# A change to a kernel

A Trainium2 kernel in Tile. Each change is traced through the code before it is run; then its result is given, and at the end why.

## The inputs

From the reference program:

~~~python
kernel_name = 'mk_recurrent_d1_jaxref_r4_6bab86'
~~~

The reference program's inputs, by name, type and shape:

~~~text
L0_attn_x: float32 [2, 2048, 256]
L0_attn_in_proj_w: float32 [1024, 256]
L0_attn_conv_w: float32 [512, 4]
L0_attn_conv_b: float32 [512]
L0_attn_x_proj_w: float32 [48, 512]
L0_attn_dt_proj_w: float32 [512, 16]
L0_attn_dt_proj_b: float32 [512]
L0_attn_A_log: float32 [512, 16]
L0_attn_D: float32 [512]
L0_attn_out_proj_w: float32 [256, 512]
L0_attn_mlp_w1: float32 [1024, 256]
L0_attn_mlp_w2: float32 [256, 1024]
L0_ffn_gate_w: float32 [256, 8]
L0_ffn_gate_b: float32 [8]
L0_ffn_w1: float32 [8, 256, 1024]
L0_ffn_b1: float32 [8, 1024]
L0_ffn_w2: float32 [8, 1024, 256]
L0_ffn_b2: float32 [8, 256]
~~~

## The kernel

This version passes the check below. Parts that the changes do not touch are left out, as marked.

~~~python
from contextlib import ExitStack
import concourse.bass as bass
import concourse.tile as tile
from concourse import mybir
from concourse.bass import ts
from concourse.masks import make_identity
from concourse._compat import with_exitstack
F32 = mybir.dt.float32
AF = mybir.ActivationFunctionType
ALU = mybir.AluOpType
AX = mybir.AxisListType
NB, L, DM = 2, 2048, 256
DI, DS, DR, KC = 512, 16, 16, 4
NE, FF, TOPK = 8, 1024, 2
NT = NB * L
P = 128
T = 512
NBLK = NT // T
CPB = L // T
J = T // P
KM = DM // P
ND = DI // P
NH = FF // P
NI = NT // P
TS = 256
JS = TS // P
NTILE = (NT * TOPK + NE * (TS - 1)) // TS
NSLOT = NTILE * TS
NCEIL = NT // TS
LN_EPS = 1e-05
RMS_EPS = 1.1920929e-07
C_CONVW = 0
C_CONVB = C_CONVW + ND * KC
C_DTB = C_CONVB + ND
C_D = C_DTB + ND
C_ALOG = C_D + ND
NPAR = C_ALOG + ND * DS
@with_exitstack
def kernel_body(
    ctx: ExitStack,
# ... lines 41 to 47 stand in the diff
    out_wT: bass.AP,
    mlp_w1T: bass.AP,
    mlp_w2T: bass.AP,
    gate_w: bass.AP,
    gate_b: bass.AP,
    w1: bass.AP,
    w2: bass.AP,
    b1: bass.AP,
    b2: bass.AP,
    out: bass.AP,
):
    nc = tc.nc
    PSUM = bass.MemoryType.PSUM
# ... lines 61 to 70 stand in the diff
    dram = ctx.enter_context(tc.tile_pool(name="dram", bufs=2, space=DRAM))
    spill = ctx.enter_context(tc.tile_pool(name="spill", bufs=1, space=DRAM))
# ... lines 73 to 128 stand in the diff
    xnd = [spill.tile([P, J, DM], F32, tag=f"xnd{b}", name=f"xnd{b}") for b in range(NBLK)]
    xrd = [spill.tile([P, KM, T], F32, tag=f"xrd{b}", name=f"xrd{b}") for b in range(NBLK)]
    x1d = [spill.tile([P, J, DM], F32, tag=f"x1d{b}", name=f"x1d{b}") for b in range(NBLK)]
    xs_d = spill.tile([NSLOT, DM], F32, tag="xs_d", name="xs_d")
    ys_d = spill.tile([NSLOT, DM], F32, tag="ys_d", name="ys_d")
    def newton(y, v, tmp, n):
        for _ in range(n):
            nc.vector.tensor_mul(tmp, y, y)
            nc.vector.tensor_mul(tmp, tmp, v)
            nc.vector.tensor_scalar(tmp, tmp, -0.5, 1.5, ALU.mult, ALU.add)
            nc.vector.tensor_mul(y, y, tmp)
    def rsqrt(y, v, tmp):
        nc.scalar.activation(y, v, AF.Ln)
        nc.scalar.activation(y, y, AF.Exp, scale=-0.5)
        newton(y, v, tmp, 1)
    I32 = mybir.dt.int32
    def rsqrt_by_bits(y, v, tmp):
        nc.vector.tensor_single_scalar(
            tmp.bitcast(I32), v.bitcast(I32), 1, ALU.logical_shift_right
        )
        nc.vector.tensor_scalar(
            y.bitcast(I32), tmp.bitcast(I32), -1, 0x5F3759DF, ALU.mult, ALU.add
# ... lines 151 to 159 stand in the diff
            for j in range(J):
# ... lines 161 to 175 stand in the diff
            nc.vector.tensor_scalar(
                xn[:, j, :], xt[:, j, :], mv[:, i, 0:1], rstd[:, i : i + 1],
# ... lines 178 to 209 stand in the diff
        def cols(name, n, dt=F32):
            return small.tile([P, n], dt, tag=name, name=name, bufs=1)
        sh = [P, NI, NE]
# ... lines 213 to 219 stand in the diff
        fore = cols("fore", NE)
        nc.gpsimd.iota(
            fore, pattern=[[-1, NE]], base=NE, channel_multiplier=0,
            allow_small_or_imprecise_dtypes=True,
        )
        top = [cols(f"top{k}", NI) for k in range(TOPK)]
        pr = tmp3("pr")
        for k in range(TOPK):
            left = lg
            if k:
                left = tmp3("left")
                nc.vector.scalar_tensor_tensor(left, sel[0], -3e38, lg, ALU.mult, ALU.add)
            nc.vector.tensor_reduce(top[k], left, AX.X, ALU.max)
            nc.vector.tensor_tensor(
                sel[k], left, top[k].unsqueeze(2).to_broadcast(sh), ALU.is_equal
            )
            nc.vector.tensor_tensor(
                sel[k], sel[k], fore.unsqueeze(1).to_broadcast(sh), ALU.mult
            )
            first = cols(f"first{k}", NI)
            nc.vector.tensor_reduce(first, sel[k], AX.X, ALU.max)
            nc.vector.tensor_tensor(
                sel[k], sel[k], first.unsqueeze(2).to_broadcast(sh), ALU.is_equal
            )
        nc.vector.tensor_tensor(
            pr, lg, top[0].unsqueeze(2).to_broadcast(sh), ALU.subtract
# ... lines 246 to 272 left out
        pt = ps_h.tile([P, NE, NI], F32, tag="h", name="ptotal")
# ... lines 274 to 319 left out
    class Later:
        now = 0
        at_once = True
        queue = []
        def put(self, work, frees=None, after=1):
            if self.at_once:
                work()
            else:
                self.queue.append((self.now + after, frees, work))
        def run(self):
            due = [q for q in self.queue if q[0] <= self.now]
            self.queue = [q for q in self.queue if q[0] > self.now]
            for q in due:
                q[2]()
        def free(self, tag, n):
            last = max(
                (i for i, q in enumerate(self.queue) if q[1] and q[1][0] == tag and q[1][1] <= n),
                default=-1,
            )
            for q in self.queue[: last + 1]:
                q[2]()
            self.queue = self.queue[last + 1 :]
    later = Later()
    count = {"h": 0, "o": 0, "x1": 0}
    pair_of = []
    held = []
    def bank(tag, shape, name):
        n = count[tag]
        count[tag] += 1
# ... lines 349 to 355 stand in the diff
        xps = {}
# ... lines 357 to 390 stand in the diff
            for d in range(ND):
# ... lines 392 to 398 stand in the diff
            return xd
        exs, lost = {}, {}
        def exp_v(d, xd):
            pd, _ = bank("h", [P, T], f"pd{c}_{d}")
            nc.tensor.matmul(pd, dtw_sb[:, ts(d, P)], xd[0:DR, :], start=True, stop=True)
            ex = rows.tile([P, T], F32, tag="yk", name=f"ex{c}_{d}")
            dt = chan.tile([P, T], F32, tag="dt", name=f"dt{c}_{d}")
            nc.scalar.activation(ex, pd, AF.Abs, bias=dt_b[:, d : d + 1])
            nc.scalar.activation(dt, pd, AF.Relu, bias=dt_b[:, d : d + 1])
# ... lines 408 to 419 stand in the diff
                nc.gpsimd.tensor_tensor(dt, dt, ls, ALU.add)
            later.put(total)
        project(0)
# ... lines 423 to 442 stand in the diff
        while pair_of:
            yield "wait"
        pair_of.append(c)
        exp_v(0, xd)
        yield MM
        exp_v(1, xd)
        yield MM
        for d in range(ND):
            yield "wait"
            yield "wait"
# ... lines 453 to 460 stand in the diff
    def load_bc(c, g):
        for i, which in enumerate("BC"):
            t = bcp.tile([P, 2, T], F32, tag=f"{which}{g}", name=f"{which}{c}_{g}")
            r = i * DS + 2 * g
            nc.sync.dma_start(
                t, bcd[c][r : r + 2, :].unsqueeze(0).to_broadcast([P, 2, T])
            )
            bct[c, which, g] = t
    def gate_z(c, d):
        pz, n = bank("h", [P, T], f"pz{c}_{d}")
        for k in range(KM):
            nc.tensor.matmul(
# ... lines 473 to 479 stand in the diff
            lambda: nc.vector.scalar_tensor_tensor(sz, sz, 1.0, pz, ALU.add, ALU.mult), n
        )
        yield 2 * MM
    x1s = {}
    def out_proj(c, hf):
        xn = rows.tile([P, JS, DM], F32, tag="xs", name=f"xnr{c}_{hf}", bufs=3)
        nc.sync.dma_start(xn, xnd[c][:, ts(hf, JS), :])
        while held:
            yield "wait"
        po, n = bank("o", [P, JS, DM], f"po{c}_{hf}")
        for j in range(JS):
            for d in range(ND):
                nc.tensor.matmul(
                    po[:, j, :], szs[c, d][:, ts(hf * JS + j, P)], ow_sb[:, d, :],
                    start=(d == 0), stop=(d == ND - 1),
                )
        def add():
            nc.vector.tensor_tensor(xn, po, xn, ALU.add)
            nc.sync.dma_start(x1d[c][:, ts(hf, JS), :], xn)
        later.put(add, n)
        yield 4 * MM
        yield "wait"
        yield "wait"
    def half_w1(name, a1, h):
        t1 = wpool.tile([P, KM, FF // 2], F32, tag="w1", name=f"w1_{name}_{h}")
        nc.sync.dma_start(
            t1, a1[:, ts(h, FF // 2)].rearrange("(k p) f -> p k f", p=P)
# ... lines 507 to 509 left out
        t2 = wpool.tile([P, NH // 2, DM], F32, tag="w2", name=f"w2_{name}_{h}")
# ... lines 511 to 514 left out
    class Ffn:
# ... lines 516 to 518 left out
        def load_w1(self, h):
            self.w1.append(half_w1(self.name, self.a1, h))
        def load_w2(self, h):
            self.w2.append(half_w2(self.name, self.a2, h))
        def transpose(self):
            pt, _ = bank("h", [P, KM, TS], f"pxs{self.name}")
            for k in range(KM):
                for j in range(JS):
                    nc.tensor.transpose(pt[:, k, ts(j, P)], self.xr[:, j, ts(k, P)], ident)
            self.xT = rows.tile([P, KM, TS], F32, tag="xsT", name=f"xsT{self.name}", bufs=1)
            nc.scalar.copy(self.xT, pt)
        def pair(self, c0):
            ph, n = bank("h", [P, 2, TS], f"ph{self.name}_{c0}")
            hc = hpool.tile([P, 2, TS], F32, tag="hid", name=f"hid{self.name}_{c0}")
            for q in range(2):
                c = c0 + q
                for k in range(KM):
                    nc.tensor.matmul(
                        ph[:, q, :], self.w1[c // (NH // 2)][:, k, ts(c % (NH // 2), P)],
                        self.xT[:, k, :], start=(k == 0), stop=(k == KM - 1),
                    )
            self.act(hc, ph, c0, n)
            self.hid.append(hc)
        def second(self, po, j, first):
            for c in range(NH):
                nc.tensor.matmul(
                    po[:, j, :], self.hid[c // 2][:, c % 2, ts(j, P)],
                    self.w2[c // (NH // 2)][:, c % (NH // 2), :],
                    start=(first and c == 0), stop=(c == NH - 1),
                )
        def run(self, nxt):
# ... lines 550 to 561 stand in the diff
            yield 2 * MM
            self.pair(6)
            yield 2 * MM
            if nxt:
                nxt.ready()
            yield from self.finish()
            if nxt:
                nxt.last_load()
    class Expert(Ffn):
        def __init__(self, i):
            super().__init__(f"e{i}")
            self.i = i
        def begin(self):
            i = self.i
            e = nc.sync.value_load(expert_of[0:1, i : i + 1], min_val=0, max_val=NE - 1)
            self.a1 = w1[bass.ds(e, 1)].rearrange("o d f -> (o d) f")
            self.a2 = w2[bass.ds(e, 1)].rearrange("o f d -> (o f) d")
            self.b1 = small.tile([P, NH], F32, tag="b1", name=f"b1_{i}")
            nc.sync.dma_start(self.b1, b1[bass.ds(e, 1)].rearrange("o p c -> (o p) c"))
            self.e = e
        def last_load(self):
            self.load_w2(1)
            self.b2 = small.tile([1, DM], F32, tag="b2", name=f"b2_{self.i}", bufs=1)
            nc.sync.dma_start(self.b2, b2[bass.ds(self.e, 1)].rearrange("o q d -> (o q) d"))
        def rows(self):
            i = self.i
            self.xr = rows.tile([P, JS, DM], F32, tag="xs", name=f"xs{i}", bufs=3)
            nc.sync.dma_start(
                self.xr, xs_d[ts(i, TS), :].rearrange("(j p) d -> p j d", p=P)
            )
        def ready(self):
            self.transpose()
        def act(self, hc, ph, c0, n):
            for q in range(2):
                nc.scalar.activation(
                    hc[:, q, :], ph[:, q, :], AF.Relu, bias=self.b1[:, c0 + q : c0 + q + 1]
                )
        def finish(self):
            i = self.i
# ... lines 601 to 607 stand in the diff
            held.clear()
            ys = rows.tile([P, JS, DM], F32, tag="ys", name=f"ys{i}")
            nc.scalar.copy(ys, po)
            nc.sync.dma_start(
                ys_d[ts(i, TS), :].rearrange("(j p) d -> p j d", p=P), ys
            )
            yield 5 * MM
    class Mlp(Ffn):
        def __init__(self, c, hf):
            super().__init__(f"m{c}_{hf}")
            self.c, self.hf = c, hf
            self.a1, self.a2 = mlp_w1T, mlp_w2T
        def begin(self):
            pass
        def last_load(self):
            self.load_w2(1)
        def rows(self):
            self.n_x1 = count["x1"]
            count["x1"] += 1
            later.free("x1", self.n_x1 - 2)
            self.x1 = rows.tile([P, JS, DM], F32, tag="x1", name=f"x1{self.name}")
            nc.sync.dma_start(self.x1, x1d[self.c][:, ts(self.hf, JS), :])
            self.xr = rows.tile([P, JS, DM], F32, tag="xs", name=f"xr{self.name}", bufs=3)
            ss = small.tile([P, 4, JS], F32, tag="ss", name=f"ss{self.name}")
            for j in range(JS):
                nc.scalar.activation(
                    self.xr[:, j, :], self.x1[:, j, :], AF.Square,
                    accum_out=ss[:, 0, j : j + 1],
                )
            def scale():
                ms, r, tmp = ss[:, 1, :], ss[:, 2, :], ss[:, 3, :]
                nc.vector.tensor_scalar(ms, ss[:, 0, :], 1.0 / DM, RMS_EPS, ALU.mult, ALU.add)
                rsqrt_by_bits(r, ms, tmp)
                for j in range(JS):
                    nc.scalar.activation(
                        self.xr[:, j, :], self.x1[:, j, :], AF.Copy, scale=r[:, j : j + 1]
                    )
            self.scale = scale
        def ready(self):
# ... lines 647 to 652 stand in the diff
            )
        def finish(self):
            c, hf = self.c, self.hf
            i0 = c * J + hf * JS
            while pair_of:
                yield "wait"
            pair_of.append(self.name)
            yk = [
                rows.tile([P, JS, DM], F32, tag="yk", name=f"yk{self.name}_{k}") for k in range(TOPK)
            ]
            for j in range(JS):
                for k in range(TOPK):
                    nc.gpsimd.indirect_dma_start(
                        out=yk[k][:, j, :], out_offset=None, in_=ys_d,
                        in_offset=bass.IndirectOffsetOnAxis(
                            ap=slot[:, k, i0 + j : i0 + j + 1], axis=0
                        ),
                        bounds_check=NSLOT - 1,
                        oob_is_err=False,
                    )
            xo = rows.tile([P, JS, DM], F32, tag="ys", name=f"xo{self.name}")
            tok = slice(c * T + hf * TS, c * T + (hf + 1) * TS)
            nc.sync.dma_start(xo, x[tok, :].rearrange("(j p) d -> p j d", p=P))
            yield "wait"
            po, n = bank("o", [P, JS, DM], f"pom{self.name}")
            held.append(self.name)
            self.second(po, 0, True)
            yield 4 * MM
            self.second(po, 1, True)
            held.clear()
            x1 = self.x1
            def total():
                nc.vector.scalar_tensor_tensor(x1, po, 0.5, x1, ALU.mult, ALU.add)
            later.put(total, n)
            for j in range(JS):
                for k in range(TOPK):
                    nc.scalar.activation(
                        yk[k][:, j, :], yk[k][:, j, :], AF.Copy,
# ... lines 691 to 696 stand in the diff
                nc.gpsimd.tensor_tensor(yk[0], yk[0], x1, ALU.mult)
                nc.gpsimd.tensor_tensor(xo, xo, yk[0], ALU.add)
                nc.sync.dma_start(out[tok, :].rearrange("(j p) d -> p j d", p=P), xo)
# ... lines 700 to 737 stand in the diff
    ]
    def all_ffn(upto):
        for n, f in enumerate(ffns):
            if n == 0:
                f.begin()
                f.load_w1(0)
                f.load_w1(1)
                f.load_w2(0)
                f.rows()
                f.last_load()
                yield "wait"
                f.ready()
                yield 2 * MM
            nxt = ffns[n + 1] if n + 1 < len(ffns) else None
            while isinstance(nxt, Mlp) and nxt.c not in ready_blocks:
                yield "wait"
            yield from f.run(nxt)
    ready_blocks = set()
    zs, projs, chain = [], [], []
    side = [all_ffn(None)]
    NS = NBLK * ND * (DS // 2)
    at = [(c, d, g) for c in range(NBLK) for d in range(ND) for g in range(DS // 2)]
    def exps(n, q):
        if n >= NS:
            return
        c, d, g = at[n]
        da = ps_a.tile([P, T], F32, tag="da", name=f"da{c}_{d}_{g}_{q}")
        nc.scalar.activation(
            da, dts[c, d], AF.Exp, scale=a_neg[:, d, 2 * g + q : 2 * g + q + 1]
        )
        das[n, q] = da
    def accumulate(n):
        c, d, g = at[n]
# ... lines 771 to 780 stand in the diff
            later.put(
                lambda: nc.vector.scalar_tensor_tensor(sz, y, 0.5, sz, ALU.mult, ALU.mult)
            )
    def save(n):
        c, d, g = at[n]
        if c % CPB != CPB - 1:
            nc.scalar.copy(hs[c][:, d, 2 * g : 2 * g + 2], hts[n][:, :, T - 1])
# ... lines 788 to 797 stand in the diff
                break
            try:
                got = next(work[0])
            except StopIteration:
                work.pop(0)
# ... lines 803 to 896 stand in the diff
    from concourse.bass_utils import run_bass_kernel_spmd
    a = {k: np.asarray(v) for k, v in inputs.items()}
    def channels(v):
        v = v.reshape(v.shape[0] // P, P, -1)
        return v.transpose(1, 0, 2).reshape(P, -1)
    par = np.concatenate(
        [
            channels(a["L0_attn_conv_w"]),
            channels(a["L0_attn_conv_b"]),
            channels(a["L0_attn_dt_proj_b"]),
            channels(a["L0_attn_D"]),
            channels(a["L0_attn_A_log"]),
        ],
        axis=1,
    )
# ... lines 912 to 918 stand in the diff
        "out_wT": a["L0_attn_out_proj_w"].T,
        "mlp_w1T": a["L0_attn_mlp_w1"].T,
        "mlp_w2T": a["L0_attn_mlp_w2"].T,
        "gate_w": a["L0_ffn_gate_w"],
        "gate_b": a["L0_ffn_gate_b"].reshape(1, NE),
        "w1": a["L0_ffn_w1"],
        "w2": a["L0_ffn_w2"],
        "b1": a["L0_ffn_b1"].reshape(NE, NH, P).transpose(0, 2, 1),
        "b2": a["L0_ffn_b2"].reshape(NE, 1, DM),
    }
    nc = bacc.Bacc("TRN2", target_bir_lowering=False, num_devices=1)
    arrays, args = {}, []
    for name, v in host.items():
        v = np.ascontiguousarray(v)
        arrays[f"in_{name}"] = v
        args.append(
            nc.dram_tensor(f"in_{name}", v.shape, mybir.dt.from_np(v.dtype), kind="ExternalInput").ap()
        )
    args.append(nc.dram_tensor("out_0", (NT, DM), F32, kind="ExternalOutput").ap())
# ... lines 938 to 940 left out
    return r.results[0]["out_0"].reshape(NB, L, DM)
~~~

## The check

Each version is built for the chip and then run in the instruction-level simulator with its race detector on. The run must end, and the outputs must be finite and agree with the reference within bounds. A version can fail by a data race, a semaphore race, a deadlock, NaN or inf, wrong values, a read of memory that it has not written, or a refusal by the build. The simulator fills memory that was never written with NaN and refuses most reads of bytes that still belong to an earlier tile. Tile gives a tile its slot at its first write; tiles of one tag take their slots in the order in which the code first writes them, while other ready work may be reordered; a deadlock over slots is found when the kernel is built.

## Change 1, to the kernel above

~~~diff
--- before.py
+++ after.py
@@ -41,7 +41,6 @@
     tc: tile.TileContext,
     x: bass.AP,
     par: bass.AP,
-    cb_row: bass.AP,
     in_wT: bass.AP,
     xp_wT: bass.AP,
     dt_wT: bass.AP,
@@ -61,10 +60,10 @@
     DRAM = bass.MemoryType.DRAM
     const = ctx.enter_context(tc.tile_pool(name="const", bufs=1))
     keep = ctx.enter_context(tc.tile_pool(name="keep", bufs=1))
-    wpool = ctx.enter_context(tc.tile_pool(name="w", bufs=3))
+    wpool = ctx.enter_context(tc.tile_pool(name="w", bufs=4))
     hpool = ctx.enter_context(tc.tile_pool(name="hid", bufs=4))
     rows = ctx.enter_context(tc.tile_pool(name="rows", bufs=2))
-    chan = ctx.enter_context(tc.tile_pool(name="chan", bufs=5))
+    chan = ctx.enter_context(tc.tile_pool(name="chan", bufs=6))
     work = ctx.enter_context(tc.tile_pool(name="work", bufs=4))
     bcp = ctx.enter_context(tc.tile_pool(name="bc", bufs=1))
     small = ctx.enter_context(tc.tile_pool(name="small", bufs=2))
@@ -73,56 +72,58 @@
     ps_a = ctx.enter_context(tc.tile_pool(name="ps_a", bufs=2, space=PSUM))
     ps_1 = ctx.enter_context(tc.tile_pool(name="ps_1", bufs=1, space=PSUM))
     ps_h = ctx.enter_context(tc.tile_pool(name="ps_h", bufs=3, space=PSUM))
+    ordered = ctx.enter_context(tc.manual_schedule())
     xts = []
-    for b in range(NBLK):
+    def load_x(b):
         xt = bcp.tile([P, J, DM], F32, tag=f"B{b}", name=f"xt{b}")
-        if b == 0:
-            nc.sync.dma_start(xt, x[0:T, :].rearrange("(j p) d -> p j d", p=P))
+        nc.sync.dma_start(xt, x[b * T : (b + 1) * T, :].rearrange("(j p) d -> p j d", p=P))
         xts.append(xt)
+    load_x(0)
     par_sb = const.tile([P, NPAR], F32, tag="par", name="par_sb")
     nc.sync.dma_start(par_sb, par)
+    for b in range(1, NBLK):
+        load_x(b)
     in_sb = const.tile([P, KM, 2 * DI], F32, tag="in_w", name="in_sb")
     nc.sync.dma_start(in_sb, in_wT.rearrange("(k p) c -> p k c", p=P))
     gw_sb = const.tile([P, KM, NE], F32, tag="gw", name="gw_sb")
     nc.sync.dma_start(gw_sb, gate_w.rearrange("(k p) e -> p k e", p=P))
     gb_sb = const.tile([P, NE], F32, tag="gb", name="gb_sb")
     nc.sync.dma_start(gb_sb, gate_b.to_broadcast([P, NE]))
-    for b in range(1, NBLK):
-        nc.sync.dma_start(
-            xts[b], x[b * T : (b + 1) * T, :].rearrange("(j p) d -> p j d", p=P)
-        )
-        if b == 1:
-            cb_sb = const.tile([1, DI], F32, tag="cb", name="cb_sb")
-            nc.sync.dma_start(cb_sb, cb_row)
-            xp_sb = const.tile([P, ND, DR + 2 * DS], F32, tag="xp_w", name="xp_sb")
-            nc.sync.dma_start(xp_sb, xp_wT.rearrange("(d p) c -> p d c", p=P))
-            dtw_sb = const.tile([DR, DI], F32, tag="dt_w", name="dtw_sb")
-            nc.sync.dma_start(dtw_sb, dt_wT)
+    xp_sb = const.tile([P, ND, DR + 2 * DS], F32, tag="xp_w", name="xp_sb")
+    nc.sync.dma_start(xp_sb, xp_wT.rearrange("(d p) c -> p d c", p=P))
+    dtw_sb = const.tile([DR, DI], F32, tag="dt_w", name="dtw_sb")
+    nc.sync.dma_start(dtw_sb, dt_wT)
     ow_sb = const.tile([P, ND, DM], F32, tag="ow", name="ow_sb")
     nc.sync.dma_start(ow_sb, out_wT.rearrange("(d p) m -> p d m", p=P))
     ident = const.tile([P, P], F32, tag="ident", name="ident")
     make_identity(nc, ident)
-    ones = const.tile([1, T], F32, tag="ones", name="ones")
-    nc.vector.memset(ones, 1.0)
-    conv_w = par_sb[:, C_CONVW:C_CONVB]
+    ones = const.tile([1, P], F32, tag="ones", name="ones")
+    nc.gpsimd.memset(ones, 1.0)
+    minus1 = const.tile([P, 1], F32, tag="minus1", name="minus1")
+    nc.gpsimd.memset(minus1, -1.0)
+    conv_w = par_sb[:, C_CONVW:C_CONVB].rearrange("p (d k) -> p d k", k=KC)
+    conv_b = par_sb[:, C_CONVB:C_DTB]
     dt_b = par_sb[:, C_DTB:C_D]
     d_skip = par_sb[:, C_D:C_ALOG]
+    table = [None]
+    def act_table(name):
+        if table[0] != name:
+            nc.scalar.preload_act_table_set(name)
+            table[0] = name
+    WITH_LN, WITH_TANH = "natural_log_exp_and_others", "exp_and_others"
     a_neg = const.tile([P, ND, DS], F32, tag="a_neg", name="a_neg")
     a_flat = a_neg.rearrange("p d s -> p (d s)")
+    act_table(WITH_LN)
     nc.scalar.activation(a_flat, par_sb[:, C_ALOG:NPAR], AF.Exp)
-    nc.vector.tensor_scalar_mul(a_flat, a_flat, -1.0)
-    cdiag = const.tile([P, ND * KC, P], F32, tag="cdiag", name="cdiag")
-    for n in range(ND * KC):
-        nc.gpsimd.tensor_scalar(
-            cdiag[:, n, :], ident, conv_w[:, n : n + 1], None, ALU.mult
-        )
+    nc.gpsimd.tensor_scalar(a_flat, a_flat, -1.0, None, ALU.mult)
     ddiag = const.tile([P, ND, P], F32, tag="ddiag", name="ddiag")
     for d in range(ND):
         nc.gpsimd.tensor_scalar(
             ddiag[:, d, :], ident, d_skip[:, d : d + 1], 0.5, ALU.mult, ALU.mult
         )
-    lg = rows.tile([P, NI, NE], F32, tag="ys", name="lg")
+    lgp = ps_1.tile([P, NI, NE], F32, tag="y", name="lgp")
     unr = small.tile([P, NI], F32, tag="unr", name="unr", bufs=1)
+    gwt = rows.tile([NE, T], F32, tag="ys", name="gwt")
     prob = keep.tile([P, TOPK, NI], F32, tag="prob", name="prob")
     slot = keep.tile([P, TOPK, NI], mybir.dt.uint32, tag="slot", name="slot")
     expert_of = keep.tile([P, NTILE], mybir.dt.int32, tag="expert_of", name="expert_of")
@@ -151,9 +152,10 @@
         )
         newton(y, v, tmp, 3)
     xrT = {}
-    stat = rows.tile([P, 7, NI], F32, tag="x1", name="stat")
+    stat = rows.tile([P, 8, NI], F32, tag="x1", name="stat")
     mv = stat[:, 0:2, :].rearrange("p a i -> p (a i)").rearrange("p (i a) -> p i a", a=2)
     var, rstd, tmp0, ms, r_all = (stat[:, 2 + i, :] for i in range(5))
+    off = stat[:, 7, :]
     def statistics():
         for b in range(NBLK):
             st = hpool.tile([P, J, nc.vector.BN_STATS_DIM], F32, tag="hid", name=f"st{b}")
@@ -161,15 +163,24 @@
                 nc.vector.bn_stats(st[:, j, :], xts[b][:, j, :])
                 nc.vector.bn_aggr(mv[:, b * J + j, :], st[:, j, :])
         nc.vector.tensor_scalar_add(var, mv[:, :, 1], LN_EPS)
-        nc.scalar.preload_act_table_set("natural_log_exp_and_others")
         rsqrt(rstd, var, tmp0)
         nc.vector.tensor_mul(ms, rstd, rstd)
         nc.vector.tensor_mul(ms, ms, mv[:, :, 1])
         nc.vector.tensor_scalar_add(ms, ms, RMS_EPS)
         rsqrt(r_all, ms, tmp0)
         nc.vector.tensor_mul(unr, ms, r_all)
+        nc.vector.tensor_mul(tmp0, rstd, r_all)
+        nc.vector.scalar_tensor_tensor(off, mv[:, :, 0], -1.0, tmp0, ALU.mult, ALU.mult)
+    xns = []
     def norm(b):
         xt = xts[b]
+        xr = work.tile([P, J, DM], F32, tag="h", name=f"xr{b}")
+        for j in range(J):
+            i = b * J + j
+            nc.scalar.activation(
+                xr[:, j, :], xt[:, j, :], AF.Identity,
+                scale=tmp0[:, i : i + 1], bias=off[:, i : i + 1],
+            )
         xn = bcp.tile([P, J, DM], F32, tag=f"C{b}", name=f"xn{b}")
         for j in range(J):
             i = b * J + j
@@ -178,32 +189,29 @@
                 ALU.subtract, ALU.mult,
             )
         nc.sync.dma_start(xnd[b], xn)
-        xr = work.tile([P, J, DM], F32, tag="h", name=f"xr{b}")
-        for j in range(J):
-            i = b * J + j
-            if b:
-                nc.gpsimd.tensor_scalar(
-                    xr[:, j, :], xn[:, j, :], r_all[:, i : i + 1], None, ALU.mult
-                )
-            else:
-                nc.scalar.activation(xr[:, j, :], xn[:, j, :], AF.Copy, scale=r_all[:, i : i + 1])
+        xns.append(xn)
         pool, tag = (work, "h") if b else (rows, "xrT")
         xrT[b] = pool.tile([P, KM, T], F32, tag=tag, name=f"xrT{b}")
         for k in range(KM):
-            pt = ps_h.tile([P, T], F32, tag="h", name=f"pt{b}_{k}")
+            pt, _ = bank("h", [P, T], f"pt{b}_{k}")
             for j in range(J):
                 nc.tensor.transpose(pt[:, ts(j, P)], xr[:, j, ts(k, P)], ident)
-            nc.scalar.copy(xrT[b][:, k, :], pt)
+            if k:
+                nc.vector.tensor_copy(xrT[b][:, k, :], pt)
+            else:
+                nc.scalar.copy(xrT[b][:, k, :], pt)
         if b > 0:
             nc.sync.dma_start(xrd[b], xrT[b])
-        pg = ps_1.tile([P, J, NE], F32, tag="o", name=f"pg{b}")
+    def logits(b):
+        pg, _ = bank("o", [NE, T], f"pg{b}")
+        for k in range(KM):
+            nc.tensor.matmul(
+                pg, gw_sb[:, k, :], xrT[b][:, k, :], start=(k == 0), stop=(k == KM - 1)
+            )
+        nc.scalar.copy(gwt, pg)
+    def logits_back(b):
         for j in range(J):
-            for k in range(KM):
-                nc.tensor.matmul(
-                    pg[:, j, :], xrT[b][:, k, ts(j, P)], gw_sb[:, k, :],
-                    start=(k == 0), stop=(k == KM - 1),
-                )
-        nc.scalar.copy(lg[:, b * J : (b + 1) * J, :], pg)
+            nc.tensor.transpose(lgp[:, b * J + j, :], gwt[:, ts(j, P)], ident[0:NE, 0:NE])
     def gate_and_route():
         def tmp3(name, shape=None):
             return hpool.tile(shape or [P, NI, NE], F32, tag="hid", name=name)
@@ -213,7 +221,8 @@
         sel = [
             rows.tile(sh, F32, tag="yk", name=f"sel{k}") for k in range(TOPK)
         ]
-        nc.vector.tensor_tensor(lg, lg, unr.unsqueeze(2).to_broadcast(sh), ALU.mult)
+        lg = rows.tile(sh, F32, tag="ys", name="lg")
+        nc.vector.tensor_tensor(lg, lgp, unr.unsqueeze(2).to_broadcast(sh), ALU.mult)
         nc.vector.tensor_tensor(
             lg, lg, gb_sb.unsqueeze(1).to_broadcast(sh), ALU.add
         )
@@ -349,7 +358,7 @@
         later.free(tag, n - (3 if tag == "h" else 1))
         pool = ps_h if tag == "h" else ps_1
         return pool.tile(shape, F32, tag=tag, name=name), (tag, n)
-    MM = 0.43
+    MM = 0.86
     carry, xcs, dts, szs, bcd, bct = {}, {}, {}, {}, {}, {}
     def front(c):
         first, last = c % CPB == 0, c % CPB == CPB - 1
@@ -357,34 +366,38 @@
         if not last:
             carry[c] = small.tile([P, ND, KC - 1], F32, tag="cx", name=f"cx{c}")
         def project(d):
-            px, _ = bank("h", [P, T], f"px{c}_{d}")
+            px, n = bank("h", [P, T], f"px{c}_{d}")
             for k in range(KM):
                 nc.tensor.matmul(
                     px, in_sb[:, k, ts(d, P)], xrT[c][:, k, :],
                     start=(k == 0), stop=(k == KM - 1),
                 )
-            xp = chan.tile([P, KC - 1 + T], F32, tag="xp", name=f"xp{c}_{d}", bufs=2)
-            if first:
-                nc.gpsimd.memset(xp[:, 0 : KC - 1], 0.0)
-            else:
-                nc.scalar.copy(xp[:, 0 : KC - 1], carry[c - 1][:, d, :])
-            nc.scalar.copy(xp[:, KC - 1 :], px)
+            v = chan.tile([P, T], F32, tag="xc", name=f"xc{c}_{d}")
+            nc.scalar.activation(
+                v, px, AF.Identity, scale=conv_w[:, d, KC - 1 : KC], bias=conv_b[:, d : d + 1]
+            )
             if not last:
                 nc.scalar.copy(carry[c][:, d, :], px[:, T - KC + 1 :])
-            xps[d] = xp
-        def convolve(d):
-            pv, n = bank("h", [P, T], f"pv{c}_{d}")
-            nc.tensor.matmul(pv, cb_sb[:, ts(d, P)], ones, start=True, stop=False)
-            for k in range(KC):
-                nc.tensor.matmul(
-                    pv, cdiag[:, d * KC + k, :], xps[d][:, k : k + T],
-                    start=False, stop=(k == KC - 1),
-                )
-            xc = chan.tile([P, T], F32, tag="xc", name=f"xc{c}_{d}")
-            nc.scalar.activation(xc, pv, AF.Tanh, scale=0.5)
-            xcs[c, d] = xc
+            xps[d] = px, n
+            xcs[c, d] = v
+            def taps():
+                for s in range(1, KC):
+                    w = conv_w[:, d, KC - 1 - s : KC - s]
+                    nc.vector.scalar_tensor_tensor(
+                        v[:, s:], px[:, 0 : T - s], w, v[:, s:], ALU.mult, ALU.add
+                    )
+                    if not first:
+                        nc.vector.scalar_tensor_tensor(
+                            v[:, 0:s], carry[c - 1][:, d, KC - 1 - s :], w, v[:, 0:s],
+                            ALU.mult, ALU.add,
+                        )
+            later.put(taps)
+        def silu(d):
+            (px, n), v = xps[d], xcs[c, d]
+            act_table(WITH_TANH)
+            nc.scalar.activation(px, v, AF.Tanh, scale=0.5)
             later.put(
-                lambda: nc.vector.scalar_tensor_tensor(xc, xc, 1.0, pv, ALU.add, ALU.mult), n
+                lambda: nc.vector.scalar_tensor_tensor(v, px, 1.0, v, ALU.add, ALU.mult), n
             )
         def project_x():
             px, _ = bank("h", [DR + 2 * DS, T], f"pxd{c}")
@@ -392,7 +405,7 @@
                 nc.tensor.matmul(
                     px, xp_sb[:, d, :], xcs[c, d], start=(d == 0), stop=(d == ND - 1)
                 )
-            xd = chan.tile([DR + 2 * DS, T], F32, tag="xp", name=f"xd{c}", bufs=2)
+            xd = rows.tile([DR + 2 * DS, T], F32, tag="xd", name=f"xd{c}", bufs=1)
             nc.scalar.activation(xd, px, AF.Copy, scale=0.5)
             bcd[c] = dram.tile([2 * DS, T], F32, tag="bcd", name=f"bcd{c}")
             nc.sync.dma_start(bcd[c], xd[DR : DR + 2 * DS, :])
@@ -408,12 +421,12 @@
             nc.scalar.activation(ex, ex, AF.Exp, scale=-1.0)
             ls = rows.tile([P, T], F32, tag="xs", name=f"ls{c}_{d}", bufs=3)
             exs[d], lost[d], dts[c, d] = ex, ls, dt
-            def rest():
-                nc.gpsimd.tensor_scalar(ls, ex, 1.0, -1.0, ALU.add, ALU.add)
-                nc.gpsimd.tensor_tensor(ls, ls, ex, ALU.subtract)
-            later.put(rest)
+            nc.scalar.activation(ls, ex, AF.Identity, bias=1.0)
+            nc.scalar.activation(ls, ls, AF.Identity, bias=minus1)
+            later.put(lambda: nc.gpsimd.tensor_tensor(ls, ls, ex, ALU.subtract))
         def log_v(d):
             ex, ls, dt = exs[d], lost[d], dts[c, d]
+            act_table(WITH_LN)
             nc.scalar.activation(ex, ex, AF.Ln, bias=1.0)
             def total():
                 nc.gpsimd.tensor_tensor(ls, ex, ls, ALU.subtract)
@@ -423,20 +436,13 @@
         yield 2 * MM
         project(1)
         yield 2 * MM
-        convolve(0)
-        yield 5 * MM
-        project(2)
-        yield 2 * MM
-        convolve(1)
-        yield 5 * MM
-        project(3)
-        yield 2 * MM
-        convolve(2)
-        yield 5 * MM
-        yield "third"
-        convolve(3)
-        yield 5 * MM
-        yield "wait"
+        for d in range(ND):
+            yield "wait"
+            silu(d)
+            yield "wait"
+            if d + 2 < ND:
+                project(d + 2)
+                yield 2 * MM
         yield "wait"
         xd = project_x()
         yield 4 * MM
@@ -453,8 +459,6 @@
             log_v(d)
             yield "wait"
             if d + 2 < ND:
-                if d + 2 == ND - 1:
-                    yield "last"
                 exp_v(d + 2, xd)
                 yield MM
         pair_of.clear()
@@ -473,7 +477,8 @@
                 pz, in_sb[:, k, DI + d * P : DI + (d + 1) * P], xrT[c][:, k, :],
                 start=(k == 0), stop=(k == KM - 1),
             )
-        sz = chan.tile([P, T], F32, tag="sz", name=f"sz{c}_{d}")
+        sz = chan.tile([P, T], F32, tag="sz", name=f"sz{c}_{d}", bufs=5)
+        act_table(WITH_TANH)
         nc.scalar.activation(sz, pz, AF.Tanh, scale=0.5)
         szs[c, d] = sz
         later.put(
@@ -550,12 +555,12 @@
             if nxt:
                 nxt.begin()
                 nxt.load_w1(0)
+                nxt.load_w1(1)
             self.pair(0)
             yield 2 * MM
             self.pair(2)
             yield 2 * MM
             if nxt:
-                nxt.load_w1(1)
                 nxt.load_w2(0)
                 nxt.rows()
             self.pair(4)
@@ -601,7 +606,7 @@
             po, _ = bank("o", [P, JS, DM], f"poe{i}")
             held.append(i)
             for j in range(JS):
-                nc.tensor.matmul(po[:, j, :], ones[:, 0:P], self.b2, start=True, stop=False)
+                nc.tensor.matmul(po[:, j, :], ones, self.b2, start=True, stop=False)
                 self.second(po, j, False)
                 if j == 0:
                     yield 5 * MM
@@ -647,6 +652,7 @@
             self.scale()
             self.transpose()
         def act(self, hc, ph, c0, n):
+            act_table(WITH_TANH)
             nc.scalar.activation(hc, ph, AF.Tanh, scale=0.5)
             later.put(
                 lambda: nc.vector.scalar_tensor_tensor(hc, hc, 1.0, ph, ALU.add, ALU.mult), n
@@ -691,6 +697,7 @@
                         scale=prob[:, k, i0 + j : i0 + j + 1],
                     )
             nc.gpsimd.tensor_tensor(yk[0], yk[0], yk[1], ALU.add)
+            act_table(WITH_TANH)
             nc.scalar.activation(yk[1], yk[0], AF.Tanh)
             def gated():
                 nc.vector.scalar_tensor_tensor(yk[0], yk[1], 1.0, yk[0], ALU.add, ALU.mult)
@@ -700,38 +707,44 @@
                 pair_of.clear()
             later.put(gated, ("x1", self.n_x1), after=3)
             yield 4 * MM
+    def tick():
+        later.now += 1
+        later.run()
     statistics()
-    norm(0)
-    for _ in front(0):
-        pass
-    for b in range(1, NBLK):
+    later.at_once = False
+    first = front(0)
+    for b in range(NBLK):
         norm(b)
-    for g in range(DS // 2):
-        load_bc(0, g)
+        tick()
+        if b:
+            logits_back(b - 1)
+        logits(b)
+        for got in first:
+            if got == "wait":
+                break
+    logits_back(NBLK - 1)
+    tick()
+    for got in first:
+        if got == "wait":
+            tick()
+    tick()
     gate_and_route()
-    zeros = wpool.tile([P, NSLOT // P * DM // 32], F32, tag="w2", name="zeros")
-    nc.gpsimd.memset(zeros, 0.0)
-    nc.sync.dma_start(
-        xs_d.rearrange("(p r) d -> p (r d)", p=P).rearrange("p (o n) -> p o n", o=32),
-        zeros.unsqueeze(1).to_broadcast([P, 32, NSLOT // P * DM // 32]),
-    )
-    scatters = [(i, k) for i in range(NI) for k in range(TOPK)]
-    src = {}
-    def scatter(i, k):
-        b = i // J
-        if b not in src:
-            src[b] = wpool.tile([P, J, DM], F32, tag="w1", name=f"xns{b}")
-            nc.sync.dma_start(src[b], xnd[b])
-        r = nc.gpsimd.indirect_dma_start(
-            out=xs_d,
-            out_offset=bass.IndirectOffsetOnAxis(ap=slot[:, k, i : i + 1], axis=0),
-            in_=src[b][:, i % J, :],
-            in_offset=None,
-            bounds_check=NSLOT - 1,
-            oob_is_err=False,
-        )
-        tc.declare_no_dep(r.ins, group="to_slots", reason="other rows")
-        tc.add_to_no_dep_group("to_slots", r.ins)
+    turn = small.tile([P, 1], F32, tag="turn", name="turn", bufs=1)
+    for i in range(NI):
+        for k in range(TOPK):
+            r = nc.gpsimd.indirect_dma_start(
+                out=xs_d,
+                out_offset=bass.IndirectOffsetOnAxis(ap=slot[:, k, i : i + 1], axis=0),
+                in_=xns[i // J][:, i % J, :],
+                in_offset=None,
+                bounds_check=NSLOT - 1,
+                oob_is_err=False,
+            )
+            tc.declare_no_dep(r.ins, group="to_slots", reason="other rows")
+            tc.add_to_no_dep_group("to_slots", r.ins)
+            nc.gpsimd.memset(turn, 0.0)
+        if i % J == J - 1:
+            load_bc(0, i // J)
     hs, ys, hts, das, dus = {}, {}, {}, {}, {}
     ffns = [Expert(i) for i in range(NTILE)] + [
         Mlp(c, hf) for c in range(NBLK) for hf in range(2)
@@ -771,10 +784,11 @@
         if g == 0:
             ys[c, d] = ps_1.tile([P, T], F32, tag="y", name=f"y{c}_{d}")
             nc.tensor.matmul(ys[c, d], ddiag[:, d, :], xcs[c, d], start=True, stop=False)
-        for q in range(2):
+        nq = 1 if paired(n) else 2
+        for q in range(nq):
             nc.tensor.matmul(
                 ys[c, d], ident, hts[n][:, q, :], start=False,
-                stop=(g == DS // 2 - 1 and q == 1),
+                stop=(g == DS // 2 - 1 and q == nq - 1),
             )
         if g == DS // 2 - 1:
             y, sz = ys[c, d], szs[c, d]
@@ -788,10 +802,14 @@
     def times_c(n):
         c, d, g = at[n]
         nc.gpsimd.tensor_tensor(hts[n], hts[n], bct[c, "C", g], ALU.mult)
+        if paired(n):
+            nc.gpsimd.tensor_tensor(hts[n][:, 0, :], hts[n][:, 0, :], hts[n][:, 1, :], ALU.add)
+    def paired(n):
+        return n >= 16
     def draw(share):
         waiting = set()
         while share > 0:
-            for work in (zs, projs, chain, [] if scatters else side):
+            for work in (zs, projs, chain, side):
                 if work and id(work) not in waiting:
                     break
             else:
@@ -803,94 +821,78 @@
                 continue
             if got == "wait":
                 waiting.add(id(work))
-            elif isinstance(got, str):
-                work.insert(0, hold(got))
             else:
                 share -= got
         return min(share, 0.0)
-    marks = set()
-    def hold(mark):
-        while mark not in marks:
-            yield "wait"
     LAG = 2
-    HALF = 1.4
-    with tc.manual_schedule():
-        exps(0, 0)
-        exps(0, 1)
-        owed = 0.0
-        later.at_once = False
-        for n in range(NS):
-            c, d, g = at[n]
-            if d == 0 and g == 0 and c % CPB != CPB - 1:
-                hs[c] = small.tile([P, ND, DS], F32, tag="hs", name=f"hs{c}")
-            if g == 1:
-                zs.append(gate_z(c, d))
-            if c + 1 < NBLK:
-                if d == 0 and g == 6:
-                    xrT[c + 1] = rows.tile([P, KM, T], F32, tag="xrT", name=f"xrTr{c + 1}")
-                    nc.sync.dma_start(xrT[c + 1], xrd[c + 1])
-                if d == 1 and g == 0:
-                    marks.clear()
-                    front_next = front(c + 1)
-                    chain.append(front_next)
-                if d == 2 and g == 3:
-                    marks.add("third")
-                if d == 3 and g == 0:
-                    marks.add("last")
-            if c > 0 and d == 0 and g == 3:
-                for hf in range(2):
-                    projs.append(out_proj(c - 1, hf))
-            for q in range(2):
-                later.now += 1
-                if q == 0:
-                    if g == 0:
-                        dus[c, d] = ps_1.tile([P, T], F32, tag="du", name=f"du{c}_{d}")
-                        nc.vector.scalar_tensor_tensor(
-                            dus[c, d], dts[c, d], 0.5, xcs[c, d], ALU.mult, ALU.mult
-                        )
-                    hts[n] = work.tile([P, 2, T], F32, tag="h", name=f"h{c}_{d}_{g}")
-                    nc.vector.tensor_tensor(
-                        hts[n], dus[c, d].unsqueeze(1).to_broadcast([P, 2, T]),
-                        bct[c, "B", g], ALU.mult,
+    HALF = 2.2
+    exps(0, 0)
+    exps(0, 1)
+    owed = 0.0
+    for n in range(NS):
+        c, d, g = at[n]
+        if d == 0 and g == 0 and c % CPB != CPB - 1:
+            hs[c] = small.tile([P, ND, DS], F32, tag="hs", name=f"hs{c}")
+        if g == 1:
+            zs.append(gate_z(c, d))
+        if c + 1 < NBLK:
+            if d == 0 and g == 6:
+                xrT[c + 1] = rows.tile([P, KM, T], F32, tag="xrT", name=f"xrTr{c + 1}")
+                nc.sync.dma_start(xrT[c + 1], xrd[c + 1])
+            if d == 1 and g == 0:
+                chain.append(front(c + 1))
+        if c > 0 and d == 0 and g == 3:
+            for hf in range(2):
+                projs.append(out_proj(c - 1, hf))
+        for q in range(2):
+            later.now += 1
+            if q == 0:
+                if g == 0:
+                    dus[c, d] = ps_1.tile([P, T], F32, tag="du", name=f"du{c}_{d}")
+                    nc.vector.scalar_tensor_tensor(
+                        dus[c, d], dts[c, d], 0.5, xcs[c, d], ALU.mult, ALU.mult
                     )
-                nc.vector.tensor_tensor_scan(
-                    hts[n][:, q, :], das[n, q], hts[n][:, q, :],
-                    0.0 if c % CPB == 0 else hs[c - 1][:, d, 2 * g + q : 2 * g + q + 1],
-                    ALU.mult, ALU.add,
+                hts[n] = work.tile([P, 2, T], F32, tag="h", name=f"h{c}_{d}_{g}")
+                nc.vector.tensor_tensor(
+                    hts[n], dus[c, d].unsqueeze(1).to_broadcast([P, 2, T]),
+                    bct[c, "B", g], ALU.mult,
                 )
-                if q == 0 and n > 0:
-                    save(n - 1)
-                    times_c(n - 1)
-                exps(n + 1, q)
-                later.run()
-                if scatters:
-                    scatter(*scatters.pop(0))
-                if q == 0 and n >= LAG:
-                    accumulate(n - LAG)
-                if q == 0 and c + 1 < NBLK and d == 3 and g > 0:
-                    load_bc(c + 1, g - 1)
-                if q == 0 and c > 0 and d == 0 and g == 0:
-                    load_bc(c, DS // 2 - 1)
-                if c > 0 and d == 0 and g == 7 and q == 1:
-                    ready_blocks.add(c - 1)
-                owed = draw(HALF + owed)
-        save(NS - 1)
-        times_c(NS - 1)
-        for n in range(NS - LAG, NS):
-            accumulate(n)
+            nc.vector.tensor_tensor_scan(
+                hts[n][:, q, :], das[n, q], hts[n][:, q, :],
+                0.0 if c % CPB == 0 else hs[c - 1][:, d, 2 * g + q : 2 * g + q + 1],
+                ALU.mult, ALU.add,
+            )
+            if q == 0 and n > 0:
+                save(n - 1)
+                times_c(n - 1)
+            exps(n + 1, q)
+            later.run()
+            if q == 0 and n >= LAG:
+                accumulate(n - LAG)
+            if q == 0 and c + 1 < NBLK and d == 3 and g > 0:
+                load_bc(c + 1, g - 1)
+            if q == 0 and c > 0 and d == 0 and g == 0:
+                load_bc(c, DS // 2 - 1)
+            if c > 0 and d == 0 and g == 7 and q == 1:
+                ready_blocks.add(c - 1)
+            owed = draw(HALF + owed)
+    save(NS - 1)
+    times_c(NS - 1)
+    for n in range(NS - LAG, NS):
+        accumulate(n)
+    later.now += 1
+    later.run()
+    for hf in range(2):
+        projs.append(out_proj(NBLK - 1, hf))
+    while projs:
         later.now += 1
         later.run()
-        for hf in range(2):
-            projs.append(out_proj(NBLK - 1, hf))
-        while projs:
-            later.now += 1
-            later.run()
-            draw(HALF)
-        ready_blocks.add(NBLK - 1)
-        while side or later.queue:
-            later.now += 1
-            later.run()
-            draw(2 * HALF)
+        draw(HALF)
+    ready_blocks.add(NBLK - 1)
+    while side or later.queue:
+        later.now += 1
+        later.run()
+        draw(2 * HALF)
 def kernel(**inputs):
     import numpy as np
     import concourse.bacc as bacc
@@ -912,7 +914,6 @@
     host = {
         "x": a["L0_attn_x"].reshape(NT, DM),
         "par": par,
-        "cb_row": a["L0_attn_conv_b"].reshape(1, DI),
         "in_wT": a["L0_attn_in_proj_w"].T,
         "xp_wT": a["L0_attn_x_proj_w"].T,
         "dt_wT": a["L0_attn_dt_proj_w"].T,
~~~

### Trace

1. Hunks in order.
- `cb_row` dropped; `wpool` 3→4, `chan` 5→6; `manual_schedule` now covers the whole body.
- x loads reordered; `ones` becomes [1,P]; `minus1`, `conv_b`, `act_table` added; `cdiag` removed; PSUM `lgp` (tag y), SBUF `gwt` (tag ys).
- `stat` gains row 7 `off`; `xr` built from `xt` with `tmp0`, `off`; `pt`, `pg` go through `bank`.
- `logits`/`logits_back` new; `lg` allocated in `gate_and_route`.
- Convolution moves to VectorE `taps`; `silu` writes tanh into `px`; `xd` moves to `rows`; `ls` on ScalarE.
- `load_w1(1)` earlier; `sz` bufs=5.
- Prologue interleaved through `tick`; the `zeros` fill of `xs_d` removed; scatters read `xns`; `turn` memsets; `load_bc(0, g)` after scatters.
- `paired` sums halves on GpSimd; `hold`/`marks` removed; MM, HALF changed.

2. SBUF per partition, changes in bytes. w1 slot 2·512·4 = 4096, w2 slot 4·256·4 = 4096: +8192. Old `zeros` was 80·256/32·4 = 2560, under the slot. `chan`: xc +2048, dt +2048, sz unchanged, `xp` gone (2 × about 2060, −4120). `rows` xd +2048. `cdiag` 16·128·4 = −8192, `cb` −2048, `ones` −1536. Net about −1.5 KiB, so the total shrinks. PSUM: da 2, h 3, tags y, o, du 1 each = 8 banks. `lgp` is 32·8·4 = 1024 B, `pg` 2048 B; both fit one bank.

3. Normalisation. `xr = xt·tmp0 + off` with `tmp0 = rstd·r_all`, `off = −mean·tmp0`, equal to (x−mean)·rstd·r_all. `tmp0` is written after the second `rsqrt` has used it as scratch. The x1 tag holding `stat` has 2 slots and `Mlp.rows` comes long after the last `norm`. Values match the old form.

4. Prologue bank counts, h tag with 3 slots, `free(tag, n-3)`.
- b=0: pt h0, h1; tick now=1; project(0) px0 h2, project(1) px1 h3, both taps queued at 2; "wait".
- b=1: pt h4 (slot of h1), pt h5 (slot of px0). `free("h", 2)` finds nothing: taps carry `frees=None` and the silu work is not yet queued. Then tick runs taps(0), taps(1); `silu(0)` writes px0; its closing multiply is queued at 3 with ("h",2).
Does pt h5 need px0's slot? Live h tiles at that point: px0, px1, pt h4. h4 is released after `nc.scalar.copy(xrT[b][:, 0, :], pt)`, which depends on nothing later. Slots come from the free pool at first write, so h5 takes h4's slot. Step 4's "slot of px0" label was wrong; no ring is fixed.
- b=2: h6, h7; tick now=3 runs the multiply reading px0; project(2) h8 takes a free slot. `silu(1)`.
- b=3: h9, h10 with px1, px2 live: one slot cycling; tick frees px1; project(3).
- b=4, 5: silu(2), silu(3) and their multiplies follow the same pattern. At most two px tiles stay live beside one transient.

5. Work tag h, 4 slots, [P,4,256] and [P,2,512], both 4096 B. `xrT[b]` is read by `logits(b)` in the same trip and by the spill DMA; `xr` is released after the transposes. `front(0)` reads `xrT[0]` in `rows`. No long holder.

6. `gwt` single tile: `logits_back(b-1)` reads it before `logits(b)` overwrites; tracked write-after-read. `gwt[:, ts(j,P)]` is [8,128], transposed with `ident[0:8,0:8]` into [128,8] fp32; nothing accumulates in `lgp`, so cleared bits are harmless. All 32 column groups are written before `lg` reads. Tag ys: `gwt` and `lg` fill 2 slots.

7. Front progress. After silu(3) at b=4…: waits consumed one per trip give b=0 first wait, b=1 silu(0), b=2 project(2) up to d=1's first wait, b=3 silu(1). Step 4 ran silu(1) one trip early; the live count is still px1, px2 plus one transient at b=3, 4 until b=4's tick frees px1, then project(3). `project_x` runs in the tail loop, after a tick following silu(3), so `xcs` are final. `ptotal` finds free slots.

8. Taps. For s=1..3, `v[:, s:] += px[:, 0:T-s]·w[3-s]`; the head uses `carry[:, d, 3-s:]`, width s, the last s inputs of the previous block. At most one PSUM input each. `carry` is copied from `px` before `silu` overwrites it, both on ScalarE with a tracked dependency. In the main loop a "wait" ends that generator's draw and `later.run()` of the next half-step runs taps before `silu`. Main-loop slots: px0, px1 held across waits while `gate_z` and `pair` use the third; their releasing work is flushed by `free("h", n-3)` when needed, but an allocation at n with n−1's multiply still queued and both px live finds no slot. Example: project(0) h k, project(1) h k+1 (shares 1.72 each against 2.2 exhaust the draw); next step: chain waits, side `pair(0)` takes k+2; share 0.48 left after `owed`-free draw lets `pair(2)` take k+3 while, for an `Mlp`, k+2's multiply is queued. Its VectorE multiply is issued later but depends only on k+2, so the slot frees unless VectorE stalls earlier on k+3; taps and scans do not. A cycle is possible, not shown.

9. `paired`: n≥16 adds half 1 into half 0 after `save` has read the states and C is applied; `stop` at `q == nq-1`. Sum preserved.

10. Removed block: the `zeros` fill of `xs_d`. NTILE = (8192 + 8·255)//256 = 39, NSLOT = 9984; the 2560 B in step 2 should be 78·8·4 = 2496 B. Scatters write 32·2·128 = 8192 rows, so 1792 rows of `xs_d` are never written. `Expert.rows` loads `xs_d[ts(i, TS), :]` whole for i = 0..38. Any expert whose count is not a multiple of 256 has padding rows, and unused tail tiles are all padding. Those rows are unwritten DRAM, NaN-filled or refused as an uninitialised read. No printed line writes them any more. If the read passes, `transpose` takes in NaN data, and matmuls carry NaN in padding columns into `hc`, `po`, `ys`, `ys_d`. Gathers take only real slots, so `out` could stay finite, but NaN would turn up on the way. The first event is the DMA read of never-written rows, at the first expert tile with padding.

11. Remaining: `load_bc(0, g)` reuses tags B{g}, C{g} after the scatters of block g release `xn`; ordered. `wpool` 4 slots hold two experts' w1 halves. Act-table preloads change only timing unless a wrong set is active; Tanh, Exp, Identity lie in the named sets.

12. Weighing. Certain on every schedule: the read of 1792 unwritten rows of `xs_d` by `Expert.rows`, with NaN following from it. Possible and earlier if real: a slot cycle on tag h at build, not established. The forecast is the unwritten read, with NaN reported instead as the close alternative and a pass possible only if padding NaN is tolerated.

Verdict before the run: it reads memory that it has not written, or goes out of bounds (chance of passing: 22 in 100).

### Result

The version produced NaN or inf.

~~~text
NonfiniteError: xs_d_175 has 40704 nan elements, 62.109375%
~~~

## Trying a fix

Step 10 found this fault. The reported share makes `xs_d_175` a 65536-element tile, `TS` by `DM`, and its 40704 NaN elements are 159 unwritten padding rows beside 97 scattered ones. A repair must zero `xs_d` before the scatters; the removed `zeros` fill did that.

~~~diff
--- before.py
+++ after.py
@@ -730,4 +730,10 @@
     tick()
     gate_and_route()
+    zeros = wpool.tile([P, NSLOT // P * DM // 32], F32, tag="w2", name="zeros")
+    nc.gpsimd.memset(zeros, 0.0)
+    nc.sync.dma_start(
+        xs_d.rearrange("(p r) d -> p (r d)", p=P).rearrange("p (o n) -> p o n", o=32),
+        zeros.unsqueeze(1).to_broadcast([P, 32, NSLOT // P * DM // 32]),
+    )
     turn = small.tile([P, 1], F32, tag="turn", name="turn", bufs=1)
     for i in range(NI):
~~~

The fill writes 128 · 32 · 624 = 9984 · 256 elements, all of `xs_d`, and is not in `to_slots`, so every scatter waits for it. `zeros` takes 2496 B inside an existing 4096 B slot of tag `w2`, so no space is added, and its one reader ends before the slot is needed again. The slots of tag `h` already passed the build. What remains is a fault later in the main loop, a race or wrong values, that the early NaN stop hid. Chance of passing: 84 in 100.

The patched version passed the check.

The run confirms the cure: the NaN stop is gone and none of the feared later faults followed; the patched version was not run on a chip. The try's "makes `xs_d_175` a 65536-element tile" is false: `xs_d` has 9984 · 256 elements, and 65536 is the size of one expert's load from it. The try's "must zero" is too strict: the rule asks that the rows be written, with finite values, and not that they hold zero. The patch gives up the fill's removal and keeps the rest of the change.

## Why change 1 failed

The rule comes from the check: every row a load reads must have been written before it. In the passing kernel the `zeros` fill met it for the whole-tile load in `Expert.rows`. Change 1 removes that fill, and the scatters write only 8192 of the 9984 rows.

On a chip (not run) the padding rows would hold bytes that this kernel never wrote. The Trainium skill, "TensorE: Matmul & The Clock Gate", describes a transpose as a matmul against the identity; whether harm follows there is not shown.

The trace in hindsight. Step 10 decided it; the forecast unwritten read was reported as NaN in `xs_d`, and the patched version passed.

False steps:
- Step 2, "80·256/32·4 = 2560": 2496, corrected in step 10.
- Step 4, `silu(1)` at b=2: b=3, corrected in step 7.
- Step 4, "tick frees px1; project(3)" at b=3: that tick runs only the taps of px2, and `project(3)` runs at b=4.
- Step 4, "b=4, 5: silu(2), silu(3)": b=5 and b=7.
- Step 4, "tick now=3 runs the multiply": `free("h", 3)` at h6 flushes it first.
- Step 7, "silu(3) at b=4": b=7.
- Step 7, "b=4's tick frees px1": `free("h", 8)` at h11 flushes that multiply earlier.
- Step 8, "share 0.48 left after `owed`-free draw": two projections in one draw leave `owed` at −1.24 or less, so the next draw starts with at most 0.96, and `pair(0)` at 1.72 ends it before `pair(2)`.

Step 8's possible slot cycle did not occur: the build succeeded, and the patched version keeps those lines. Step 10's placement of padding rested on left-out routing lines; that at least 1792 rows stay unwritten did not.

To carry over. When a change removes the fill of a DRAM buffer that an indirect scatter writes and fixed-size tile loads read back, compare the rows scattered with the rows loaded. Any excess rows that no other write covers are read unwritten.
